# A change to a kernel

A Trainium2 kernel in Tile. Each change is traced through the code before it is run; then its result is given, and at the end why.

## The inputs

From the reference program:

~~~python
kernel_name = 'mk_seq_postln_d1_jaxref_r4_c9e7ab'
_drawn_inputs = setup_inputs
def setup_inputs(seed: int=0):
    np.random.seed(seed)
    _w = jnp.asarray
    def _L0_attn_setup():
        import jax, jax.numpy as jnp
        import numpy as np
        B, T, D_MODEL, D_STATE = (8, 512, 256, 64)
        key = jax.random.key(seed)
        ks = jax.random.split(key, 11)
        def lecun(k, shape):
            fan_in = shape[0]
            return jax.random.normal(k, shape, jnp.float32) / jnp.sqrt(jnp.float32(fan_in))
        return {'x': jax.random.normal(ks[0], (B, T, D_MODEL), jnp.float32), 'W_in': lecun(ks[1], (D_MODEL, D_STATE)), 'b_in': jnp.zeros((D_STATE,), jnp.float32), 'W_gate': lecun(ks[2], (D_MODEL, D_MODEL)), 'b_gate': jnp.zeros((D_MODEL,), jnp.float32), 'A': lecun(ks[3], (D_STATE, D_STATE)), 'Bm': lecun(ks[4], (D_STATE, D_STATE)), 'C': lecun(ks[5], (D_MODEL, D_STATE)), 'D': lecun(ks[6], (D_MODEL, D_STATE)), 'W_out': lecun(ks[7], (D_MODEL, D_MODEL)), 'b_out': jnp.zeros((D_MODEL,), jnp.float32)}
    _L0_attn_in = _L0_attn_setup()
    def _L0_ffn_setup():
        import jax, jax.numpy as jnp
        import numpy as np
        def _binarize(w):
            alpha = jax.lax.stop_gradient(jnp.mean(jnp.abs(w), axis=1, keepdims=True))
            bw = alpha * jnp.sign(w)
            return w + jax.lax.stop_gradient(bw - w)
        key = jax.random.key(seed)
        k1, k2, k3, k4, k5 = jax.random.split(key, 5)
        D, H = (256, 1024)
        x = jax.random.normal(k1, (64, 196, D), dtype=jnp.float32)
        w1 = jax.random.normal(k2, (H, D), dtype=jnp.float32) * 0.02
        b1 = jax.random.normal(k3, (H,), dtype=jnp.float32) * 0.02
        w2 = jax.random.normal(k4, (D, H), dtype=jnp.float32) * 0.02
        b2 = jax.random.normal(k5, (D,), dtype=jnp.float32) * 0.02
        return {'x': x, 'w1': w1, 'b1': b1, 'w2': w2, 'b2': b2}
    _L0_ffn_in = _L0_ffn_setup()
    _d = {'L0_attn_x': _L0_attn_in['x'], 'L0_attn_W_in': _L0_attn_in['W_in'], 'L0_attn_b_in': _L0_attn_in['b_in'], 'L0_attn_W_gate': _L0_attn_in['W_gate'], 'L0_attn_b_gate': _L0_attn_in['b_gate'], 'L0_attn_A': _L0_attn_in['A'], 'L0_attn_Bm': _L0_attn_in['Bm'], 'L0_attn_C': _L0_attn_in['C'], 'L0_attn_D': _L0_attn_in['D'], 'L0_attn_W_out': _L0_attn_in['W_out'], 'L0_attn_b_out': _L0_attn_in['b_out'], 'L0_ffn_w1': _L0_ffn_in['w1'], 'L0_ffn_b1': _L0_ffn_in['b1'], 'L0_ffn_w2': _L0_ffn_in['w2'], 'L0_ffn_b2': _L0_ffn_in['b2']}
    _x0 = _d['L0_attn_x']
    _d['L0_attn_x'] = jax.random.normal(jax.random.fold_in(jax.random.key(seed), 1), (2, 4096, 256), dtype=_x0.dtype)
    del _x0
    return _d
def setup_inputs(seed=0):
    import zlib
    import numpy as np
    out = dict(_drawn_inputs(seed))
    spreads = {'L0_attn_b_in': (0.0, 0.52), 'L0_attn_b_gate': (0.0, 0.727), 'L0_attn_b_out': (0.0, 0.1)}
    factors = {'L0_ffn_b1': 8.0, 'L0_ffn_b2': 2.923}
    for name, (base, spread) in spreads.items():
        noise = np.random.default_rng([zlib.crc32(name.encode()), seed]).standard_normal(out[name].shape)
        drawn = base * np.exp(spread * noise) if base else spread * noise
        out[name] = jnp.asarray(drawn.astype(out[name].dtype))
    for name, factor in factors.items():
        out[name] = (out[name] * factor).astype(out[name].dtype)
    return out
~~~

## The kernel

This version passes the check below.

~~~python
from contextlib import ExitStack
import concourse.bass as bass
import concourse.tile as tile
from concourse import mybir
from concourse._compat import with_exitstack
from concourse.masks import make_identity
FP = mybir.dt.float32
FR = mybir.dt.float32r
I32 = mybir.dt.int32
AF = mybir.ActivationFunctionType
ALU = mybir.AluOpType
AX = mybir.AxisListType
PSUM = bass.MemoryType.PSUM
P = 128
B, T, DM, S, H = 2, 4096, 256, 64, 1024
KD = DM // P
KH = H // P
SEG = 64
L = T // SEG
WARM = 40
N = 512
W = B * SEG
SPC = N // W
NC = L // SPC
TB = N // P
EPS = 1e-5
TOL = 2.0**-20
TGB = 9
XTB = 8
EARLY = 500
TOP, LOW = slice(0, S), slice(S, P)
@with_exitstack
def gated_recurrence_then_binary_ffn(
    ctx: ExitStack,
    tc: tile.TileContext,
    x: bass.AP,
    xT: bass.AP,
    W_in_AB: bass.AP,
    biases: bass.AP,
    W_gate: bass.AP,
    CD: bass.AP,
    W_out: bass.AP,
    b_out: bass.AP,
    w1: bass.AP,
    w1T: bass.AP,
    w2T: bass.AP,
    b2: bass.AP,
    out: bass.AP,
):
    nc = tc.nc
    cp = ctx.enter_context(tc.tile_pool(name="const", bufs=1))
    xp = ctx.enter_context(tc.tile_pool(name="xin", bufs=2))
    wk = ctx.enter_context(tc.tile_pool(name="work", bufs=2))
    sm = ctx.enter_context(tc.tile_pool(name="small", bufs=4))
    p_s = ctx.enter_context(tc.tile_pool(name="p_s", bufs=1, space=PSUM))
    p_m = ctx.enter_context(tc.tile_pool(name="p_m", bufs=1, space=PSUM))
    p_1 = ctx.enter_context(tc.tile_pool(name="p_1", bufs=3, space=PSUM))
    p_2 = ctx.enter_context(tc.tile_pool(name="p_2", bufs=1, space=PSUM))
    st = cp.tile([P, L + 1, B, SEG], FP, name="st")
    h_of, u_of = st[TOP], st[LOW]
    wab = cp.tile([P, KD * S + P], FP, name="wab")
    w_in = [wab[:, bass.ts(k, S)] for k in range(KD)]
    ab = wab[:, KD * S :]
    cd = cp.tile([P, DM], FP, name="cd")
    w_gate = cp.tile([P, KD, DM], FP, name="w_gate")
    w_out = cp.tile([P, KD, DM], FP, name="w_out")
    sg1 = cp.tile([P, KD, H], FR, name="sg1")
    sg2 = cp.tile([P, KH, DM], FR, name="sg2")
    bias_c = cp.tile([P, 1 + KD + KH], FP, name="bias_c")
    bin_c = bias_c[:, 0:1]
    b1_c = bias_c[:, 1 + KD :]
    bg_c = cp.tile([P, KD], FP, name="bg_c")
    al1 = cp.tile([P, KH], FP, name="al1")
    al2 = wk.tile([P, 2, DM], FP, tag="hlo", name="al2", bufs=3)
    bo_r = cp.tile([P, DM], FP, name="bo_r")
    b2_r = cp.tile([P, DM], FP, name="b2_r")
    al2_r = cp.tile([P, DM], FP, name="al2_r")
    ident = cp.tile([P, P], FP, name="ident")
    ones = cp.tile([P, P], FP, name="ones")
    neg_half = cp.tile([P, TB], FP, name="neg_half")
    cnt = cp.tile([P, 2], FP, name="cnt")
    flag = cp.tile([1, 1], I32, name="flag")
    flag_f = cp.tile([1, 1], FP, name="flag_f")
    x_tiles = {}
    def load_xT(c, pieces=1):
        x_tiles[c] = xp.tile([P, KD, N], FP, tag="xt", name=f"xt{c}", bufs=XTB)
        for k in range(pieces):
            cut = slice(k * KD // pieces, (k + 1) * KD // pieces)
            nc.sync.dma_start(out=x_tiles[c][:, cut, :], in_=xT[c][:, cut, :])
    FIRST = (L - WARM) // SPC
    nc.gpsimd.memset(ones, 1.0)
    nc.gpsimd.memset(ab[:, S:], 0.0)
    nc.scalar.dma_start(out=wab[:, : KD * S + S], in_=W_in_AB)
    load_xT(FIRST, KD)
    nc.scalar.dma_start(out=bias_c, in_=biases)
    nc.sync.dma_start(out=w_gate, in_=W_gate)
    nc.gpsimd.memset(h_of[:, L - WARM, :, :], 0.0)
    nc.gpsimd.memset(h_of[:, 0, :, 0:1], 0.0)
    nc.gpsimd.memset(cnt, 0.0)
    nc.gpsimd.memset(neg_half, -0.5)
    make_identity(nc, ident)
    nc.scalar.activation(flag_f, neg_half[0:1, 0:1], AF.Gelu)
    nc.vector.tensor_scalar(bg_c, bias_c[:, 1 : 1 + KD], 0.5, None, ALU.mult)
    def u_of_chunks(*visits):
        if len(visits) == 1:
            rooms = [p_1.tile([P, N], FP, tag="h", name=f"ps_u{visits[0][0]}")]
        else:
            two = p_m.tile([P, KD, N], FP, tag="m", name=f"ps_u{visits[0][0]}")
            more = p_2.tile([P, TB, DM], FP, tag="o", name=f"ps_u{visits[1][0]}")
            rooms = [two[:, 0, :], more[:, 0 : N // DM, :].rearrange("p i d -> p (i d)"), two[:, 1, :]]
        for chunks, ps in zip(visits, rooms):
            n = N * len(chunks) // 2
            parts = [(chunks[0], 0), (chunks[1], 0) if len(chunks) == 2 else (chunks[0], 1)]
            for k in range(KD):
                for (c, i), r in zip(parts, (LOW, TOP)):
                    nc.tensor.matmul(
                        ps[r, :n],
                        w_in[k],
                        x_tiles[c][:, k, bass.ts(i, n)],
                        start=k == 0,
                        stop=k == KD - 1,
                        skip_group_check=True,
                    )
            for (c, i), r in zip(parts, (LOW, TOP)):
                to = u_of[:, bass.ds(c * SPC + i * n // W, n // W)].rearrange("p j b k -> p (j b k)")
                if r is TOP and c == FIRST:
                    nc.scalar.activation(to, ps[r, :n], AF.Identity, bias=bin_c[r, :])
                else:
                    nc.vector.tensor_scalar(to, ps[r, :n], bin_c[r, :], None, ALU.add)
            have_u.update(chunks)
        yield
    p_h = p_s.tile([P, W], FP, name="ps_s")
    def idle_products(n):
        for _ in range(n):
            nc.tensor.matmul(p_h, ones, ones, start=True, stop=True)
    def steps(j):
        nc.tensor.matmul(p_h, ab, st[:, j].rearrange("p b k -> p (b k)"), start=True, stop=True)
        nc.scalar.activation(h_of[:, j + 1].rearrange("p b k -> p (b k)"), p_h[TOP, :], AF.Tanh)
    def first_states():
        nc.scalar.copy(h_of[:, 0, :, 1:SEG], h_of[:, L, :, 0 : SEG - 1])
    def compare():
        d = cp.tile([S, B, SEG - 1], FP, name="d")
        nc.vector.tensor_sub(d, h_of[:, L, :, 0 : SEG - 1], h_of[:, 0, :, 1:SEG])
        yield
        nc.vector.tensor_mul(d, d, d)
        yield
        nc.vector.tensor_scalar(d, d, TOL * TOL, None, ALU.is_le)
        yield
        nc.vector.tensor_reduce(cnt[TOP, 0:1], d, AX.XY, ALU.add)
        yield
    def count():
        nc.tensor.matmul(p_h[0:1, 0:1], ones[:, 0:1], cnt[:, 0:1], start=True, stop=True)
        nc.vector.tensor_copy(flag, p_h[0:1, 0:1])
    def load_weights():
        nc.sync.dma_start(out=cd, in_=CD)
        nc.sync.dma_start(out=w_out, in_=W_out)
        nc.sync.dma_start(out=bo_r, in_=b_out.partition_broadcast(P))
        nc.sync.dma_start(out=b2_r, in_=b2.partition_broadcast(P))
    def halve_weights():
        nc.vector.tensor_scalar(w_out, w_out, 0.5, None, ALU.mult)
        nc.vector.tensor_scalar(bo_r, bo_r, 0.5, None, ALU.mult)
    def signs(dst, src, nm):
        for i in range(2):
            neg = wk.tile([P, N], FP, tag="xlo", name=f"neg{nm}_{i}")
            nc.vector.tensor_scalar(neg, src[:, bass.ts(i, N)], 0.0, None, ALU.is_lt)
            nc.vector.scalar_tensor_tensor(
                dst[:, bass.ts(i, N)], src[:, bass.ts(i, N)], 0.0, neg, ALU.is_gt, ALU.subtract
            )
    w_tiles = {}
    def load_w(n):
        half = bass.ts(n % 2, KH // 2)
        if n < 2:
            t = wk.tile([P, H], FP, tag="h", name=f"w1t{n}")
            nc.sync.dma_start(out=t, in_=w1T[:, n, :])
            t2 = wk.tile([P, KH // 2, DM], FP, tag="xhi", name=f"w1n{n}")
            nc.sync.dma_start(out=t2, in_=w1[:, half, :])
            w_tiles[n] = t, t2
        else:
            t = wk.tile([P, KH // 2, DM], FP, tag="h", name=f"w2t{n}")
            nc.sync.dma_start(out=t, in_=w2T[:, half, :])
            w_tiles[n] = t, None
    def prepare_w(n):
        half = bass.ts(n % 2, KH // 2)
        t, t2 = w_tiles[n]
        if n < 2:
            nc.vector.tensor_reduce(al1[:, half], t2, AX.X, ALU.add, apply_absolute_value=True)
            nc.vector.tensor_scalar(al1[:, half], al1[:, half], 1.0 / DM, None, ALU.mult)
            signs(sg1[:, n, :], t, f"a{n}")
        else:
            nc.vector.tensor_reduce(
                al2[:, n % 2, :],
                t.rearrange("p j d -> p d j"),
                AX.X,
                ALU.add,
                apply_absolute_value=True,
            )
            if n == 3:
                nc.vector.tensor_add(al2[:, 0, :], al2[:, 0, :], al2[:, 1, :])
            signs(
                sg2[:, half, :].rearrange("p j d -> p (j d)"),
                t.rearrange("p j d -> p (j d)"),
                f"b{n}",
            )
    def mean_w2():
        ps = p_1.tile([P, N], FP, tag="h", name="ps_al2")
        nc.tensor.matmul(ps[:, :DM], ones, al2[:, 0, :], start=True, stop=True)
        nc.vector.tensor_scalar(al2_r, ps[:, :DM], 1.0 / H, None, ALU.mult)
        yield
    class Stats:
        def __init__(self, r, name):
            self.r, self.name = r, name
            self.bs = sm.tile([P, TB, 6], FP, tag="bs", name=f"bs_{name}")
            self.mv = sm.tile([P, TB, 2], FP, tag="mv", name=f"mv_{name}")
            self.rs = sm.tile([P, TB], FP, tag="rs", name=f"rs_{name}")
        def gather(self, blocks):
            for i in blocks:
                nc.vector.bn_stats(self.bs[:, i, :], self.r[:, i, :])
        def merge(self, blocks):
            for i in blocks:
                nc.vector.bn_aggr(self.mv[:, i, :], self.bs[:, i, :])
        def root(self, blocks):
            cut = slice(blocks[0], blocks[-1] + 1)
            rs = self.rs[:, cut]
            nc.vector.tensor_scalar(rs, self.mv[:, cut, 1], EPS, None, ALU.add)
            nc.gpsimd.tensor_tensor(rs, rs, neg_half[:, cut], ALU.pow)
        def shift(self, blocks):
            cut = slice(blocks[0], blocks[-1] + 1)
            self.sh = sm.tile([P, TB], FP, tag="nm", name=f"nm_{self.name}_{blocks[0]}")
            nc.vector.scalar_tensor_tensor(
                self.sh[:, cut], self.mv[:, cut, 0], -1.0, self.rs[:, cut], ALU.mult, ALU.mult
            )
        def apply(self, blocks, engine):
            for i in blocks:
                r, rs = self.r[:, i, :], self.rs[:, i : i + 1]
                if engine is nc.scalar:
                    nc.scalar.activation(r, r, AF.Identity, bias=self.sh[:, i : i + 1], scale=rs)
                else:
                    nc.vector.tensor_scalar(r, r, self.mv[:, i, 0:1], rs, ALU.subtract, ALU.mult)
    def all_stats(r, name):
        st = Stats(r, name)
        for what in (st.gather, st.merge, st.root):
            what(range(TB))
        return st
    held = False
    waiting = None
    def later(what, *args):
        if waiting is None:
            what(*args)
        else:
            waiting.append((what, args))
            if len(waiting) > 1 and not held:
                what, args = waiting.pop(0)
                what(*args)
    def gates(chunks, size, x_of=lambda c: x_tiles[c.c]):
        room = size[0]
        for c in chunks:
            xt_ = x_of(c)
            c.t = wk.tile([P, KD, N], FP, tag="tg", name=f"tg{c.nm}", bufs=TGB)
            for m in range(KD):
                ps = p_1.tile([P, N], FP, tag="h", name=f"ps_g{c.nm}_{m}")
                for k in range(KD):
                    i = 0
                    while i < TB:
                        n = min(room, TB - i)
                        cut = bass.ds(i * P, n * P)
                        nc.tensor.matmul(
                            ps[:, cut],
                            w_gate[:, k, bass.ts(m, P)],
                            xt_[:, k, cut],
                            start=k == 0 and i == 0,
                            stop=k == KD - 1,
                            skip_group_check=True,
                        )
                        i += n
                        room -= n
                        if k == KD - 1 and i == TB:
                            later(c.tanh, m, ps)
                        if room == 0:
                            yield
                            room = size[0]
    class Chunk:
        def __init__(self, c, name, at=lambda a, c: a[c]):
            self.c, self.nm, self.at, self.xt = c, name, at, None
            self.far = self.in_x = False
        def load_x(self):
            self.xt = xp.tile([P, KD, N], FP, tag="xt", name=f"xt_{self.nm}", bufs=XTB)
            nc.sync.dma_start(out=self.xt, in_=self.at(xT, self.c))
        def load_gate_x(self):
            load_xT(self.c)
        def load_u(self):
            self.hu = xp.tile([P, N], FP, tag="hu", name=f"hu{self.nm}", bufs=3)
            src = u_of[:, bass.ds(self.c * SPC, SPC)]
            nc.sync.dma_start(out=self.hu[LOW, :], in_=src.rearrange("p j b k -> p (j b k)"))
        def load_h(self):
            src = h_of[:, bass.ds(self.c * SPC + 1, SPC)]
            nc.sync.dma_start(out=self.hu[TOP, :], in_=src.rearrange("p j b k -> p (j b k)"))
        def load_n(self):
            c, nm = self.c, self.nm
            self.xn = xp.tile([P, TB, DM], FP, tag="xn", name=f"xn{nm}", bufs=4)
            nc.sync.dma_start(out=self.xn, in_=self.at(x, c))
        def add_row(self, r, row):
            for i in range(TB):
                nc.gpsimd.tensor_tensor(r[:, i, :], r[:, i, :], row, ALU.add)
        def gate(self):
            yield from gates([self], [TB], lambda c: c.xt)
        def tanh(self, m, ps):
            nc.scalar.activation(
                self.t[:, m, :], ps, AF.Tanh, bias=bg_c[:, m : m + 1], scale=0.5
            )
        def mix(self):
            nm, xt_ = self.nm, self.xt
            ps = p_m.tile([P, KD, N], FP, tag="m", name=f"ps_y{nm}")
            for m in range(KD):
                nc.tensor.matmul(
                    ps[:, m, :], cd[:, bass.ts(m, P)], self.hu, start=True, stop=True
                )
                if m < KD - 1:
                    yield
            self.add_row(self.xn, bo_r)
            self.d = wk.tile([P, KD, N], FP, tag="xhi", name=f"d{nm}")
            nc.vector.tensor_sub(self.d, ps, xt_)
            yield
        def mix_end(self):
            d = self.d
            nc.vector.scalar_tensor_tensor(d, self.t, 1.0, d, ALU.add, ALU.mult)
            yield
            y = self.y = self.xt if self.in_x else self.t
            nc.vector.scalar_tensor_tensor(y, self.xt, 2.0, d, ALU.mult, ALU.add)
            yield
        def project(self, half, pool=p_m, tag="m"):
            nm = self.nm
            if half == 0:
                self.ps_z = pool.tile([P, TB, DM], FP, tag=tag, name=f"ps_z{nm}")
            last = (half + 1) * TB // 2 - 1
            for i in range(half * TB // 2, last + 1):
                for k in range(KD):
                    nc.tensor.matmul(
                        self.ps_z[:, i, :],
                        self.y[:, k, bass.ts(i, P)],
                        w_out[:, k, :],
                        start=k == 0,
                        stop=k == KD - 1,
                    )
                if i < last:
                    yield
            if half == 1:
                x1 = self.x1 = self.xn
                nc.vector.scalar_tensor_tensor(x1, self.xn, 2.0, self.ps_z, ALU.mult, ALU.add)
            yield
        def stats1(self):
            self.st1 = all_stats(self.x1, f"a{self.nm}")
            yield
        def shift(self):
            self.st1.shift(range(TB))
            yield
        def norm(self, engine=nc.scalar):
            self.st1.apply(range(TB), engine)
            yield
        def turn(self, apart=False):
            nm = self.nm
            ps = p_m.tile([P, KD, N], FP, tag="m", name=f"ps_t{nm}")
            for k in range(KD):
                for i in range(TB):
                    nc.tensor.transpose(
                        ps[:, k, bass.ts(i, P)], self.x1[:, i, bass.ts(k, P)], ident
                    )
            self.hi = wk.tile([P, KD, N], FR, tag="xhi", name=f"xhi{nm}")
            self.lo = wk.tile([P, KD, N], FR, tag="xlo", name=f"xlo{nm}")
            cuts = [slice(k, k + 1) for k in range(KD)] if apart else [slice(0, KD)]
            for k in cuts:
                nc.scalar.copy(self.hi[:, k, :], ps[:, k, :])
            for k in cuts:
                nc.vector.tensor_sub(self.lo[:, k, :], ps[:, k, :], self.hi[:, k, :].bitcast(FP))
            self.h = {}
            yield
        def blocks(self):
            nm, Q = self.nm, P // 32
            xb = wk.tile([P, DM // 32, TB, 32], FP, tag="xb", name=f"xb{nm}", bufs=1)
            nc.vector.transpose(
                out=xb, in_=self.x1.rearrange("p i (b r) -> p b i r", r=32)
            )
            self.lo = wk.tile([P, KD, N], FR, tag="xlo", name=f"xlo{nm}")
            for a in range(Q):
                for q in range(Q):
                    nc.sync.dma_start(
                        out=self.lo.bitcast(FP)[bass.ts(q, 32), :, bass.ts(a, P)],
                        in_=xb[bass.ts(a, 32), q :: Q, :, :].rearrange("p k i c -> p k (i c)"),
                    )
            yield
        def split_hi(self):
            self.hi = wk.tile([P, KD, N], FR, tag="xhi", name=f"xhi{self.nm}")
            nc.scalar.copy(self.hi, self.lo.bitcast(FP))
            yield
        def split_lo(self):
            nc.vector.tensor_sub(self.lo, self.lo.bitcast(FP), self.hi.bitcast(FP))
            self.h = {}
            self.far = True
            yield
        def rest(self):
            self.add_row(self.x1, b2_r)
            yield
        def up(self, g, apart=False):
            nm = f"{self.nm}_{g}"
            h = wk.tile([P, 2, N], FP, tag="h", name=f"h{nm}")
            hi = wk.tile([P, 2, N], FR, tag="hhi", name=f"hhi{nm}", bufs=3)
            self.h[g] = h, hi
            for i in range(2):
                j = 2 * g + i
                ps = p_1.tile([P, N], FP, tag="h", name=f"ps_h{nm}_{i}")
                for n, (k, part) in enumerate((k, p) for p in (self.hi, self.lo) for k in range(KD)):
                    nc.tensor.matmul(
                        ps,
                        sg1[:, k, bass.ts(j, P)],
                        part[:, k, :],
                        start=n == 0,
                        stop=n == 2 * KD - 1,
                    )
                to = h[:, i, :]
                if self.far:
                    to = to.rearrange("p (i a c) -> p a i c", a=P // 32, c=32)
                nc.scalar.activation(
                    to,
                    ps.rearrange("p (a i c) -> p a i c", a=P // 32, c=32) if self.far else ps,
                    AF.Gelu,
                    bias=b1_c[:, j : j + 1],
                    scale=al1[:, j : j + 1],
                )
                if i == 1:
                    for part in range(2) if apart else [slice(0, 2)]:
                        nc.scalar.copy(hi[:, part, :], h[:, part, :])
                yield
        def low(self, g, apart=False):
            h, hi = self.h[g]
            lo = wk.tile([P, 2, N], FR, tag="hlo", name=f"hlo{self.nm}_{g}", bufs=3)
            for i in range(2) if apart else [slice(0, 2)]:
                nc.vector.tensor_sub(lo[:, i, :], h[:, i, :], hi[:, i, :].bitcast(FP))
            self.h[g] = hi, lo
            yield
        def down_tiles(self, apart=False):
            nm = self.nm
            self.ps_o = p_2.tile([P, TB, DM], FP, tag="o", name=f"ps_o{nm}")
            self.banks = [(self.ps_o, tb, tb % 2 == 0) for tb in range(TB)]
            if apart:
                other = p_m.tile([P, TB, DM], FP, tag="m", name=f"ps_p{nm}")
                self.banks = [((self.ps_o, other)[tb % 2], tb // 2 * 2, True) for tb in range(TB)]
        def down_part(self, j, tb):
            ps, i, first = self.banks[tb]
            for part in self.h[j // 2]:
                nc.tensor.matmul(
                    ps[:, i, :],
                    part[:, j % 2, bass.ts(tb, P)],
                    sg2[:, j, :],
                    start=j == 0 and part is self.h[j // 2][0] and first,
                    stop=j == KH - 1 and part is self.h[j // 2][1],
                    skip_group_check=True,
                )
        def scale(self, blocks=range(TB)):
            cut = slice(blocks[0], blocks[-1] + 1)
            if blocks[0] == 0:
                self.o = wk.tile([P, TB, DM], FP, tag="o", name=f"o{self.nm}", bufs=1)
            ps, i, _ = self.banks[blocks[0]]
            row = al2_r.unsqueeze(1).to_broadcast([P, len(blocks), DM])
            nc.vector.tensor_tensor(
                self.o[:, cut, :], ps[:, i : i + len(blocks), :], row, ALU.mult
            )
        def add(self, blocks=range(TB), engine=nc.vector):
            cut = slice(blocks[0], blocks[-1] + 1)
            engine.tensor_tensor(
                self.x1[:, cut, :], self.x1[:, cut, :], self.o[:, cut, :], ALU.add
            )
            yield
        def stats(self):
            self.st2 = all_stats(self.x1, f"b{self.nm}")
            yield
        def store(self, blocks=range(TB), engine=nc.vector, queue=nc.sync):
            cut = slice(blocks[0], blocks[-1] + 1)
            if engine is nc.scalar and not hasattr(self.st2, "sh"):
                self.st2.shift(blocks)
            self.st2.apply(blocks, engine)
            queue.dma_start(
                out=self.at(out, self.c)[:, cut, :], in_=self.x1[:, cut, :]
            )
            yield
        def down(self, g, apart=False):
            if g == 0:
                self.down_tiles(apart)
            for i in range(2):
                for tb in range(TB):
                    self.down_part(2 * g + i, tb)
                if i == 0:
                    yield
            if g == KH // 2 - 1:
                self.scale()
            yield
        def down_end(self):
            st2 = self.st2 = Stats(self.x1, f"b{self.nm}")
            def products(tb):
                for j in range(KH // 2, KH):
                    self.down_part(j, tb)
                self.scale(range(tb, tb + 1))
            def add(tb):
                for _ in self.add(range(tb, tb + 1), nc.gpsimd if tb < TB - 1 else nc.vector):
                    pass
            def store(tb, engine):
                cut = slice(tb, tb + 1)
                st2.apply([tb], engine)
                queue = nc.scalar if tb % 2 else nc.sync
                queue.dma_start(out=self.at(out, self.c)[:, cut, :], in_=self.x1[:, cut, :])
            for tb in range(2):
                products(tb)
                add(tb)
            st2.gather([0])
            products(2)
            add(2)
            st2.gather([1])
            st2.merge([0, 1])
            st2.root([0, 1])
            products(3)
            add(3)
            st2.shift([0, 1])
            store(0, nc.scalar)
            store(1, nc.scalar)
            st2.gather([2, 3])
            st2.merge([2, 3])
            st2.root([2, 3])
            store(2, nc.vector)
            store(3, nc.vector)
            yield
        def redo(self):
            self.load_x()
            self.load_u()
            self.load_h()
            self.load_n()
            pieces = [self.gate, self.mix, self.mix_end, lambda: self.project(0), lambda: self.project(1)]
            pieces += [self.stats1]
            pieces += [self.shift, self.norm, self.turn, self.rest]
            for g in range(KH // 2):
                pieces += [lambda g=g, f=f: f(g) for f in (self.up, self.low, self.down)]
            for piece in pieces + [self.add, self.stats, self.store]:
                for _ in piece():
                    pass
    ch = [Chunk(c, f"{c}") for c in range(NC)]
    COST = {"u": 2000, "gate": 860, "part": 640, "mix": 860, "project": 860, "turn": 860, "up": 860, "down": 860}
    plan = [*range(L - WARM, L), *range(L)]
    done = 0
    since = 0
    have_u = set()
    def ready():
        return done < len(plan) and plan[done] // SPC in have_u
    def next_steps():
        nonlocal done
        steps(plan[done])
        done += 1
        if done == WARM:
            first_states()
        for i in range(3):
            if done == WARM + (i + 1) * SPC:
                ch[i].load_h()
        if waiting and not held:
            for what, args in waiting:
                what(*args)
            waiting.clear()
    def emit(what, pieces, pace=5600):
        nonlocal since
        for _ in pieces:
            since += COST.get(what, 0)
            if since >= pace:
                since = min(since - pace, pace // 2)
                if ready():
                    next_steps()
    def step():
        if ready():
            next_steps()
    def do(i, what, *args, pace=5600):
        if not 0 <= i < len(ch):
            return
        if what == "load":
            need = WARM + (ch[i].c + 1) * SPC
            while done < need:
                next_steps()
            ch[i].load_u()
            ch[i].load_h()
        elif what in ("load_n", "load_x", "load_gate_x"):
            getattr(ch[i], what)()
        else:
            emit(what, getattr(ch[i], what)(*args), pace)
    size = [3]
    stream = gates([ch[i] for i in (6, 7, 8, 9, 0, 1, 2, 3, 4, 5, *range(10, NC))], size)
    def parts(n, pace):
        emit("part", (next(stream) for _ in range(n)), pace)
    VISITS = {
        3: [[(7, 8)]],
        10: [[(9, 10), (11, 12)]],
        25: [[(13, 14), (15, 0)]],
        40: [[(1, 2), (3, 4), (5,)]],
    }
    AROUND = {
        3: [(load_xT, 12), (load_xT, 13)],
        6: [(load_xT, 14)],
        8: [(load_w, 0)],
        11: [(load_xT, 15), (load_xT, 0)],
        13: [(load_weights,)],
        15: [(load_w, 1)],
        17: [(load_xT, 1)],
        18: [(prepare_w, 0)],
        20: [(load_xT, 2)],
        22: [(load_w, 2)],
        23: [(halve_weights,)],
        26: [(load_xT, 3), (load_xT, 4)],
        28: [(prepare_w, 1)],
        30: [(load_w, 3), (load_xT, 5)],
        34: [(prepare_w, 2)],
        36: [(ch[0].load_u,), (ch[1].load_n,)],
        40: [(ch[1].load_u,), (ch[2].load_u,)],
        42: [(prepare_w, 3)],
        43: [(ch[0].load_n,), (ch[2].load_n,), (ch[10].load_gate_x,)],
    }
    ET = mybir.EngineType
    with tc.manual_schedule(engines={ET.PE, ET.Activation, ET.DVE, ET.Pool, ET.SP}):
        waiting = []
        for c in range(FIRST + 1, FIRST + 6):
            load_xT(c)
        idle_products(7)
        emit("u", u_of_chunks((FIRST,)), 1 << 30)
        since = 0
        for p in range(48):
            for visit in VISITS.get(p, ()):
                emit("", u_of_chunks(*visit))
                emit("u", [None], EARLY)
            for what, *args in AROUND.get(p, ()):
                what(*args)
            parts(1, EARLY)
        assert done >= WARM + SPC, done
        for i in range(6):
            ch[i].xt = x_tiles[i]
        ch[0].in_x = ch[1].in_x = True
        parts(1, 600)
        do(0, "mix", pace=850)
        do(0, "mix_end")
        held = True
        parts(2, 600)
        assert done >= WARM + 2 * SPC, done
        do(1, "mix", pace=850)
        do(1, "mix_end")
        held = False
        do(0, "project", 0, p_2, "o", pace=1700)
        do(0, "project", 1, pace=1700)
        do(0, "stats1")
        assert done >= WARM + 3 * SPC, done
        do(2, "mix", pace=1700)
        do(0, "shift")
        do(1, "project", 0, p_2, "o", pace=1700)
        do(0, "norm")
        do(1, "project", 1, pace=1700)
        do(1, "stats1")
        parts(2, 1700)
        while waiting:
            next_steps()
        waiting = None
        do(0, "turn", True)
        emit("", mean_w2())
        mixed = ch[2].mix_end()
        next(mixed)
        do(1, "norm", nc.vector)
        do(0, "rest")
        next(mixed)
        parts(3, 1700)
        end = len(ch) - 1
        parts_met = compare()
        since = -1 << 40
        size[0] = TB
        for c in range(end):
            far = 0 < c < end - 1
            if far:
                do(c + 1, "shift")
                do(c + 1, "norm")
                do(c - 1, "low", 3)
                do(c + 1, "blocks")
            do(c, "up", 0)
            if c == end - 1:
                do(c - 1, "low", 3)
                do(c + 1, "shift")
                do(c + 1, "norm")
            do(c - 1, "down", 2)
            if c > 0:
                if c in (10, 11):
                    step()
                do(c + 2, "mix")
            do(c, "low", 0)
            mixed = ch[c + 2].mix_end() if 0 < c < end - 1 else iter(())
            next(mixed, None)
            if c == end - 1:
                assert done == len(plan), done
                next(parts_met)
                next(parts_met)
            do(c + 3, "load")
            do(c + 6, "load_x")
            if c > 0 and c % 2 == 0:
                do(10 + c // 2, "load_gate_x")
            do(c, "up", 1)
            step()
            do(c - 1, "down", 3)
            next(mixed, None)
            if c <= 12 or c == end - 1:
                do(c - 1, "add")
            if c <= 12:
                do(c - 1, "stats")
            if 2 <= c <= 12:
                emit("gate", (next(stream) for _ in range(KD)))
            if c == 0:
                do(c + 1, "turn")
            do(c, "low", 1)
            if c == end - 2:
                do(c - 1, "add")
            if c > 12:
                do(c - 1, "stats")
            if c == end - 1:
                next(parts_met)
                next(parts_met)
            if c < end - 2:
                do(c + 1, "rest")
            do(c, "up", 2)
            if c == end - 1:
                do(c + 1, "turn")
                do(c + 1, "rest")
            step()
            if far:
                do(c + 1, "split_hi")
            do(c, "low", 2)
            if c < end - 2:
                do(c - 1, "store", range(TB), nc.scalar)
            do(c + 3, "load_n")
            do(c, "down", 0)
            do(c + 2, "project", 0)
            if c == end - 2:
                do(c + 1, "split_lo")
                ch[c - 1].st2.shift(range(TB))
            do(c + 2, "project", 1)
            if far and c < end - 2:
                do(c + 1, "split_lo")
            do(c + 2, "stats1")
            if c == end - 2:
                do(c + 1, "rest")
            do(c, "up", 3)
            if c >= end - 2:
                do(c - 1, "store", range(TB), nc.scalar)
            step()
            do(c, "down", 1)
        count()
        do(end, "up", 0)
        do(end - 1, "low", 3)
        do(end, "low", 0)
        do(end - 1, "down", 2)
        do(end - 1, "down", 3)
        do(end, "up", 1)
        do(end - 1, "add")
        do(end - 1, "stats")
        do(end, "low", 1)
        do(end, "up", 2)
        do(end, "low", 2)
        do(end, "down", 0, True)
        do(end, "up", 3, True)
        do(end - 1, "store", range(TB), nc.scalar)
        do(end, "low", 3, True)
        do(end, "down", 1)
        do(end, "down_end")
    hs = cp.tile([P, L + 1 + 7, B], FP, name="hs")
    met = nc.values_load(flag, min_val=0, max_val=B * S * (SEG - 1))
    with tc.If(met < B * S * (SEG - 1)):
        nc.vector.memset(hs[TOP, L, :], 0.0)
        with tc.For_i(0, SEG, 1) as k:
            nc.vector.tensor_copy(hs[TOP, 0, :], hs[TOP, L, :])
            nc.vector.tensor_copy(hs[LOW, 0:L, :].unsqueeze(3), u_of[:, 0:L, :, bass.ds(k, 1)])
            for j in range(L):
                nc.tensor.matmul(p_h[:, 0:B], ab, hs[:, j, :], start=True, stop=True)
                nc.scalar.activation(hs[TOP, j + 1, :], p_h[TOP, 0:B], AF.Tanh)
            nc.vector.tensor_copy(
                h_of[:, 1 : L + 1, :, bass.ds(k, 1)], hs[TOP, 1 : L + 1, :].unsqueeze(3)
            )
        with tc.For_i(0, NC, 1) as c:
            Chunk(c, "s", lambda a, c: a[bass.ds(c, 1)].squeeze(0)).redo()
def kernel(**inputs):
    import numpy as np
    import concourse.bacc as bacc
    from concourse.bass_utils import run_bass_kernel_spmd
    v = {k.removeprefix("L0_"): np.asarray(a) for k, a in inputs.items()}
    rows = lambda a, n: np.ascontiguousarray(a.reshape(n, P, -1).transpose(1, 0, 2))
    xs = v["attn_x"].reshape(B, SEG, L, DM).transpose(2, 0, 1, 3)
    arrays = {
        "x": xs.reshape(NC, TB, P, DM).transpose(0, 2, 1, 3),
        "xT": xs.reshape(NC, N, KD, P).transpose(0, 3, 2, 1),
        "W_in_AB": np.concatenate(
            [*v["attn_W_in"].reshape(KD, P, S), np.concatenate([v["attn_A"], v["attn_Bm"]], 0)], 1
        ),
        "biases": np.concatenate(
            [
                np.concatenate([v["attn_b_in"]] * 2).reshape(P, 1),
                v["attn_b_gate"].reshape(KD, P).T,
                v["ffn_b1"].reshape(KH, P).T,
            ],
            1,
        ),
        "W_gate": rows(v["attn_W_gate"], KD),
        "CD": np.concatenate([v["attn_C"].T, v["attn_D"].T], 0),
        "W_out": rows(v["attn_W_out"], KD),
        "b_out": v["attn_b_out"],
        "w1": rows(v["ffn_w1"], KH),
        "w1T": rows(v["ffn_w1"].T, KD),
        "w2T": rows(v["ffn_w2"].T, KH),
        "b2": v["ffn_b2"],
    }
    arrays = {f"in_{k}": np.ascontiguousarray(a) for k, a in arrays.items()}
    nc = bacc.Bacc("TRN2", target_bir_lowering=False, num_devices=1)
    args = [
        nc.dram_tensor(k, a.shape, mybir.dt.from_np(a.dtype), kind="ExternalInput").ap()
        for k, a in arrays.items()
    ]
    args.append(nc.dram_tensor("out_y", (NC, P, TB, DM), FP, kind="ExternalOutput").ap())
    with tile.TileContext(nc) as tc:
        gated_recurrence_then_binary_ffn(tc, *args)
    r = run_bass_kernel_spmd(nc, [arrays], core_ids=[0])
    y = r.results[0]["out_y"].transpose(0, 2, 1, 3).reshape(L, B, SEG, DM)
    return np.ascontiguousarray(y.transpose(1, 2, 0, 3).reshape(B, T, DM))
~~~

## The check

Each version is built for the chip and then run in the instruction-level simulator with its race detector on. The run must end, and the outputs must be finite and agree with the reference within bounds. A version can fail by a data race, a semaphore race, a deadlock, NaN or inf, wrong values, a read of memory that it has not written, or a refusal by the build. The simulator fills memory that was never written with NaN and refuses most reads of bytes that still belong to an earlier tile. Tile gives a tile its slot at its first write; tiles of one tag take their slots in the order in which the code first writes them, while other ready work may be reordered; a deadlock over slots is found when the kernel is built.

## Change 1, to the kernel above

~~~diff
--- before.py
+++ after.py
@@ -229,6 +229,13 @@
             nc.vector.scalar_tensor_tensor(
                 self.sh[:, cut], self.mv[:, cut, 0], -1.0, self.rs[:, cut], ALU.mult, ALU.mult
             )
+        def shift_alone(self, blocks):
+            cut = slice(blocks[0], blocks[-1] + 1)
+            self.sh = sm.tile([P, TB], FP, tag="nm", name=f"nm_{self.name}_{blocks[0]}")
+            nc.scalar.activation(self.sh[:, cut], self.mv[:, cut, 0], AF.Identity, scale=-1.0)
+            for i in blocks:
+                sh = self.sh[:, i : i + 1]
+                nc.scalar.activation(sh, sh, AF.Identity, scale=self.rs[:, i : i + 1])
         def apply(self, blocks, engine):
             for i in blocks:
                 r, rs = self.r[:, i, :], self.rs[:, i : i + 1]
@@ -402,7 +409,10 @@
         def up(self, g, apart=False):
             nm = f"{self.nm}_{g}"
             h = wk.tile([P, 2, N], FP, tag="h", name=f"h{nm}")
-            hi = wk.tile([P, 2, N], FR, tag="hhi", name=f"hhi{nm}", bufs=3)
+            if apart:
+                hi = xp.tile([P, 2, N], FR, tag="xt", name=f"hhi{nm}", bufs=XTB)
+            else:
+                hi = wk.tile([P, 2, N], FR, tag="hhi", name=f"hhi{nm}", bufs=3)
             self.h[g] = h, hi
             for i in range(2):
                 j = 2 * g + i
@@ -431,7 +441,10 @@
                 yield
         def low(self, g, apart=False):
             h, hi = self.h[g]
-            lo = wk.tile([P, 2, N], FR, tag="hlo", name=f"hlo{self.nm}_{g}", bufs=3)
+            if apart:
+                lo = xp.tile([P, 2, N], FR, tag="xt", name=f"hlo{self.nm}_{g}", bufs=XTB)
+            else:
+                lo = wk.tile([P, 2, N], FR, tag="hlo", name=f"hlo{self.nm}_{g}", bufs=3)
             for i in range(2) if apart else [slice(0, 2)]:
                 nc.vector.tensor_sub(lo[:, i, :], h[:, i, :], hi[:, i, :].bitcast(FP))
             self.h[g] = hi, lo
@@ -442,7 +455,10 @@
             self.banks = [(self.ps_o, tb, tb % 2 == 0) for tb in range(TB)]
             if apart:
                 other = p_m.tile([P, TB, DM], FP, tag="m", name=f"ps_p{nm}")
-                self.banks = [((self.ps_o, other)[tb % 2], tb // 2 * 2, True) for tb in range(TB)]
+                self.banks = [(self.ps_o, 0, True), (other, 0, True), self.own_bank(2)]
+        def own_bank(self, tb):
+            ps = p_1.tile([P, N], FP, tag="h", name=f"ps_q{self.nm}_{tb}")
+            return ps.rearrange("p (i d) -> p i d", d=DM), 0, True
         def down_part(self, j, tb):
             ps, i, first = self.banks[tb]
             for part in self.h[j // 2]:
@@ -485,7 +501,7 @@
             if g == 0:
                 self.down_tiles(apart)
             for i in range(2):
-                for tb in range(TB):
+                for tb in range(len(self.banks)):
                     self.down_part(2 * g + i, tb)
                 if i == 0:
                     yield
@@ -494,37 +510,38 @@
             yield
         def down_end(self):
             st2 = self.st2 = Stats(self.x1, f"b{self.nm}")
-            def products(tb):
-                for j in range(KH // 2, KH):
+            last = TB - 1
+            self.banks.append(self.own_bank(last))
+            def products(tb, blocks):
+                for j in blocks:
                     self.down_part(j, tb)
-                self.scale(range(tb, tb + 1))
-            def add(tb):
-                for _ in self.add(range(tb, tb + 1), nc.gpsimd if tb < TB - 1 else nc.vector):
+            def add(tb, engine):
+                for _ in self.add(range(tb, tb + 1), engine):
                     pass
-            def store(tb, engine):
+            def store(tb, engine, queue):
                 cut = slice(tb, tb + 1)
                 st2.apply([tb], engine)
-                queue = nc.scalar if tb % 2 else nc.sync
                 queue.dma_start(out=self.at(out, self.c)[:, cut, :], in_=self.x1[:, cut, :])
-            for tb in range(2):
-                products(tb)
-                add(tb)
-            st2.gather([0])
-            products(2)
-            add(2)
-            st2.gather([1])
-            st2.merge([0, 1])
-            st2.root([0, 1])
-            products(3)
-            add(3)
-            st2.shift([0, 1])
-            store(0, nc.scalar)
-            store(1, nc.scalar)
-            st2.gather([2, 3])
-            st2.merge([2, 3])
-            st2.root([2, 3])
-            store(2, nc.vector)
-            store(3, nc.vector)
+            for tb in range(last):
+                products(tb, range(KH // 2, KH - 2))
+            for tb in range(last):
+                products(tb, range(KH - 2, KH))
+                self.scale(range(tb, tb + 1))
+                add(tb, nc.gpsimd if tb < last - 1 else nc.vector)
+            products(last, range(KH))
+            st2.gather(range(last))
+            st2.merge(range(last))
+            st2.root(range(last))
+            self.scale([last])
+            add(last, nc.vector)
+            st2.gather([last])
+            st2.merge([last])
+            st2.root([last])
+            st2.shift_alone(range(last))
+            store(0, nc.scalar, nc.sync)
+            store(2, nc.vector, nc.sync)
+            store(1, nc.scalar, nc.scalar)
+            store(last, nc.vector, nc.sync)
             yield
         def redo(self):
             self.load_x()
~~~

### Trace

1. The diff in order:
   - `Stats.shift_alone`: new; two kinds of ScalarE activation into `self.sh` (pool `sm`, tag `nm`), reading `mv` and `rs`.
   - `up`: with `apart`, `hi` comes from `xp` tag `xt` instead of `hhi`.
   - `low`: with `apart`, `lo` comes from `xt` instead of `hlo`.
   - `down_tiles`: with `apart`, three banks: `ps_o` row 0, `other` row 0, and a `p_1` tile of tag `h`. `own_bank` is new.
   - `down`: the `tb` loop runs over `len(self.banks)`.
   - `down_end`: appends a fourth bank, reorders the products, merges statistics over blocks 0..2 and then 3, and moves the stores.

2. Which calls reach the new branches? `do(end, "up", 3, True)` and `do(end, "low", 3, True)` are the only `apart` uses of `up` and `low`; `do(end, "down", 0, True)` is the only one of `down`. `redo` passes only `g`. For every other chunk `self.banks` has TB = 4 entries, so their loop is unchanged.

3. Size and dtype of the moved tiles. `[P, 2, N]` at 4 bytes is 4096 bytes per partition, equal to `[P, KD, N]` with KD = 2, so tag `xt` does not grow. The FR dtype is kept on the tile, the writers are still `nc.scalar.copy` and `tensor_sub`, and fp32r matmul operands are produced as before.

4. Can the two new `xt` tiles wait for ever? The last `load_x` is at c = 9 (chunk 15), and the last `load_gate_x` is at c = 10 (10 + 5 = 15). The gate reads of chunk 15 fall within the stream pieces up to c = 12, and `mix_end` of chunk 15 runs at c = 13. Its `y` is `self.t`, since `in_x` is set only for chunks 0 and 1. Every older `xt` tile has had its last read emitted before `up(3)` of chunk 15, so slots come free without anything behind it.

5. `products(last, range(KH))` reads `self.h[0]` to `self.h[3]` at the very end. Do the g = 0 tiles survive? Tag `hhi` has 3 slots. The final writes are 14_3, 15_0, 15_1, 15_2. 15_0 takes the place of 14_1, last read by `down(14, 1)` at the end of the loop; 15_1 takes 14_2, read by `down(14, 2)` before `up(end, 1)`; 15_2 takes 14_3, read by `down(14, 3)`, also emitted before. 15_3 is now in `xt`, so nothing claims 15_0.
   For `hlo`: 14_3, 15_0, 15_1, 15_2, with 15_2 replacing 14_3 after `down(14, 3)`. 15_3 is in `xt` too. With 15_3 in the old tags, 15_0 would have been needed while still to be read; the move removes that cycle. In `redo` the tags are reused only after all these reads.

6. PSUM space: `p_s` 1 bank, `p_m` 2, `p_1` 3, `p_2` 2, in all 8, unchanged.
   The last `p_1` tiles by first write: `ps_h15_2_0`, `ps_h15_2_1`, `ps_q15_2` (in `down(0)`), `ps_h15_3_0`, `ps_h15_3_1`, `ps_q15_3`. `ps_q15_2` keeps one slot; the two `up(3)` tiles use the other two, each freed by its Gelu. `ps_q15_3` is first written in `products(last, ...)`. Could it wait on `ps_q15_2`? Even if it takes that slot, the release is `scale(2)`, emitted before, which needs only `products(2, ...)`, earlier on the PE. No wait points forward.

7. Accumulation flags. Entries are `(ps_o, 0, True)`, `(other, 0, True)`, `ps_q15_2` at 0, `ps_q15_3` at 0. A row is 256 fp32 = 1 KiB, and each group is alone in its 2 KiB bank. `start` is true at j = 0 with the `hi` part. The Trainium skill's PSUM page says a `first_mm` clears bits over the whole bank × quadrants; no second open group lives there to lose its bits.
   Counts: tb 0..2 receive j = 0,1 in `down(0)`, 2,3 in `down(1)`, 4,5 in the first loop of `down_end`, 6,7 in the second. tb 3 receives j = 0..7 in one run after the append. Each j comes once with `hi` and `lo`, 16 products per block.

8. Does `down(1)`, called without `apart`, rebuild the banks? `if g == 0` guards `down_tiles`; it does not. `len(self.banks)` is 3 there, and index 3 is first used after `self.banks.append`.
   `own_bank` turns `[P, 512]` into `[P, 2, 256]`; `ps[:, 0, :]` is a legal 256-column output and `scale` reads `ps[:, 0:1, :]`. The `row` broadcast is `[P, 1, DM]`.

9. `scale` and `add` per block. `self.o` is created at tb = 0; `scale([3])` with a list gives slice(3, 4) and length 1. `o14`, the single `o` slot's earlier tile, was read by `add` of chunk 14 before. Blocks 0 and 1 are added on GpSimd from SBUF operands only, 2 and 3 on VectorE. A PE write and a VectorE read now go to different banks, and each `scale` depends on its own finished group.

10. Statistics. `gather(range(3))`, `merge(range(3))` and `root(range(3))` write `bs`, `mv`, `rs` columns 0..2; the adds of 0..2 come before. Block 3 follows `add(3)`. Everything `apply` reads has a writer: columns 0..2 from the first root, column 3 from the second.

11. `shift_alone(range(3))`: first activation, `sh[:, 0:3] = -mean`; then for i = 0,1,2 `sh = sh * rs[:, i]`. That equals the old `mv * -1 * rs`. Is a column read unwritten? No, `apply` on ScalarE uses only 0 and 1. The omitted bias has a precedent in form at `AF.Tanh` and the first `AF.Gelu`; a `[P, 1]` scale is used in `up`.
    Does the ScalarE chain race? Its output becomes a pointer `bias` on the same engine, a read that the Trainium skill's VectorE page warns can be stale with a ScalarE accumulator output when unsynchronised. Tile records the read-after-write on `sh` and gives it a wait, as for Gelu followed by `nc.scalar.copy(hi..., h...)`; `manual_schedule` fixes order, and that existing pair runs inside it.

12. Stores. Order 0, 2, 1, 3: block 1's DMA is issued from ScalarE after its own apply, with the others on `nc.sync`. Each reads one distinct cut of `x1` after its apply and writes distinct DRAM rows. ScalarE never waits on something behind it: `shift_alone` needs `rs` from GpSimd, whose inputs come from VectorE work already emitted.

13. Weighing: no step ended in a fault. The riskiest new access is the late read of `self.h[0]` for block 3 with `ps_q15_3` claiming a fourth use of `p_1`. It is closed by the `xt` allocation in `up` and `low`, and by `self.scale(range(tb, tb + 1))` standing before `products(last, range(KH))`. What remains is a small doubt on builder acceptance of the scale-pointer activation with default bias. The forecast is that the version passes.

Verdict before the run: it passes the check (chance of passing: 89 in 100).

### Result

The version passed the check. It also gave the right result on a Trainium2 chip.

## Why change 1 passed

A near version deadlocked:

~~~text
DeadlockException: Deadlock detected!
Tile hhi15_3_4214 (needed by I-4227, InstTensorCopy from kernel.py::437) is waiting for a slot of tag 'hhi' of pool 'work' (bufs=3); all of that tag's slots are held by hhi15_0_4098, hhi15_1_4151, hhi15_2_4182.
If the tiles on a line above must be live at the same time, raise bufs= for their tag or give some of them another tag.
  line 830, in kernel: with tile.TileContext(nc) as tc:
~~~

From that version to this one:

~~~diff
--- before.py
+++ after.py
@@ -410,5 +410,8 @@
             nm = f"{self.nm}_{g}"
             h = wk.tile([P, 2, N], FP, tag="h", name=f"h{nm}")
-            hi = wk.tile([P, 2, N], FR, tag="hhi", name=f"hhi{nm}", bufs=3)
+            if apart:
+                hi = xp.tile([P, 2, N], FR, tag="xt", name=f"hhi{nm}", bufs=XTB)
+            else:
+                hi = wk.tile([P, 2, N], FR, tag="hhi", name=f"hhi{nm}", bufs=3)
             self.h[g] = h, hi
             for i in range(2):
@@ -439,5 +442,8 @@
         def low(self, g, apart=False):
             h, hi = self.h[g]
-            lo = wk.tile([P, 2, N], FR, tag="hlo", name=f"hlo{self.nm}_{g}", bufs=3)
+            if apart:
+                lo = xp.tile([P, 2, N], FR, tag="xt", name=f"hlo{self.nm}_{g}", bufs=XTB)
+            else:
+                lo = wk.tile([P, 2, N], FR, tag="hlo", name=f"hlo{self.nm}_{g}", bufs=3)
             for i in range(2) if apart else [slice(0, 2)]:
                 nc.vector.tensor_sub(lo[:, i, :], h[:, i, :], hi[:, i, :].bitcast(FP))
~~~

The place most likely to break is block 3's late work: `products(last, range(KH))` reads `self.h[0]` to `self.h[3]` after all the other products. So the `hi` and `lo` tiles of groups 0, 1 and 2 of the last chunk stay live until those products in `down_end`. Tag `hhi` has `bufs=3`, and `up(3)` must write its own `hi` before those products can run.

In the near version that fourth tile also had tag `hhi`. The message says so: `hhi15_3_4214` waits while `hhi15_0_4098`, `hhi15_1_4151`, `hhi15_2_4182` hold all slots. Group 0's release needs block 3's products, which are emitted after the copy that needs the slot.

Here `hi = xp.tile([P, 2, N], FR, tag="xt", ..., bufs=XTB)` under `if apart` takes the fourth tile out of the tag, and the matching line in `low` does so for `hlo`, where the same count of four against three applies. Tag `xt` can supply both: its earlier tiles, up to chunk 15's, have their last reads emitted before `up(3)`.

In the original kernel `down(0)` covered all four blocks, so group 0 was released before `up(3)` needed a slot. The deciding rule, that a tile waits for a free slot of its tag, comes from the message.

The trace in hindsight. The forecast was right. Step 5 decided it: it counted four live tiles against three slots and named the cycle that the move removes; step 4 covered the receiving tag.

Step 11 is true but thin where it says "The omitted bias has a precedent in form at `AF.Tanh` and the first `AF.Gelu`", with "a `[P, 1]` scale is used in `up`". Those two have no pointer scale, and the one in `up` has `bias=b1_c[:, j : j + 1]`. A pointer scale with the bias omitted has no printed precedent.

The result settles that doubt, which step 13 kept open: build, simulator and chip accepted it.

To carry over. When a change postpones products that read earlier groups' tiles, count the tiles of each tag live at the next first write against `bufs`, and check that any tag taking the extra tile has its old readers emitted earlier.
